# A change to a kernel

A Trainium2 kernel in Tile for eight cores. Each change is traced through the code before it is run; then its result is given, and at the end why.

## The inputs

From the reference program:

~~~python
kernel_name = 'mk_metaformer_d1_conv_nchw384_0df0a3'
~~~

The reference program's inputs, by name, type and shape, before any split over the cores:

~~~text
x: bfloat16 [8, 384, 32, 32]
L0_conv_qkv_w: bfloat16 [384, 1152]
L0_conv_qkv_b: bfloat16 [1152]
L0_conv_proj_w: bfloat16 [384, 384]
L0_conv_proj_b: bfloat16 [384]
L0_conv_mlp_w1: bfloat16 [2, 192]
L0_conv_mlp_b1: bfloat16 [192]
L0_conv_mlp_w2: bfloat16 [192, 8]
L0_conv_mlp_b2: bfloat16 [8]
L0_ffn_W1: bfloat16 [1536, 384]
L0_ffn_b1: bfloat16 [1536]
L0_ffn_W2: bfloat16 [384, 1536]
L0_ffn_b2: bfloat16 [384]
~~~

## The kernel

This version passes the check below.

~~~python
from contextlib import ExitStack
import ml_dtypes
import numpy as np
import concourse.bass as bass
from concourse import mybir
from concourse.libnrt import PhysicalAddress, get_dma_mask_from_physical, logical_to_physical_core_id
F = mybir.dt.float32
B = mybir.dt.bfloat16
ACT = mybir.ActivationFunctionType
ALU = mybir.AluOpType
AX = mybir.AxisListType
ET = mybir.EngineType
LIM = 127.99999
SHIFT = 60.0
SC = 48.0 ** -0.5
def input_shard_spec():
    return {"x": (("core_a", "core_b", "hbm"), None, None, None)}
def fl(ap):
    return ap.rearrange("p a b -> p (a b)")
def _consts():
    u, cc = np.meshgrid(31.0 - np.arange(63), 31.0 - np.arange(64), indexing="ij")
    rel = np.stack([u.reshape(-1), cc.reshape(-1), np.full(4032, 31.0)]).astype(ml_dtypes.bfloat16)
    return rel
def _group_masks():
    p, m = np.arange(128)[:, None], np.arange(12)[None]
    row = m * 128 + p
    m1 = -np.stack([(row // 307 == g) / (307.0 * 384.0) for g in range(5)], 1)
    m2 = -np.stack([(row[:, :3] // 76 == g) / (76.0 * 1536.0) for g in range(5)], 1)
    return np.concatenate([m1.reshape(128, 60), m2.reshape(128, 15)], 1).astype(np.float32)
def kernel(tc, ins, outs):
    nc = tc.nc
    x = ins["x"]
    qkv_w, qkv_b = ins["L0_conv_qkv_w"], ins["L0_conv_qkv_b"]
    proj_w, proj_b = ins["L0_conv_proj_w"], ins["L0_conv_proj_b"]
    mw1, mb1, mw2 = ins["L0_conv_mlp_w1"], ins["L0_conv_mlp_b1"], ins["L0_conv_mlp_w2"]
    W1, b1, W2, b2 = ins["L0_ffn_W1"], ins["L0_ffn_b1"], ins["L0_ffn_W2"], ins["L0_ffn_b2"]
    egrid = nc.dram_tensor("egrid", [8, 4032], B)
    bgrid = nc.dram_tensor("bgrid", [8, 4032], F)
    reld = nc.inline_tensor(_consts(), "reltab")
    idd = nc.inline_tensor(np.eye(128, dtype=np.float32), "ident")
    idbd = nc.inline_tensor(np.eye(128).astype(ml_dtypes.bfloat16), "identb")
    gmd = nc.inline_tensor(_group_masks(), "gmasks")
    pid = nc.sync.partition_id()
    with tc.sbuf_pool(name="c", bufs=1) as c, tc.sbuf_pool(name="w", bufs=2) as w, \
            tc.psum_pool(name="s", bufs=3) as psS, tc.psum_pool(name="pv", bufs=1) as psV, \
            tc.psum_pool(name="mi", bufs=1) as psM, ExitStack() as st:
        early = st.enter_context(ExitStack())
        ep = early.enter_context(tc.sbuf_pool(name="early", bufs=1))
        ms = st.enter_context(tc.manual_schedule(
            engines={ET.PE, ET.Activation, ET.DVE, ET.Pool, ET.SP}))
        ones = c.tile([128, 128], B, name="ones")
        nc.vector.memset(ones[:], 1.0)
        warm = c.tile([128, 512], B, name="warm")
        nc.vector.memset(warm[:], 1.0)
        rel = ep.tile([128, 4032], B, name="rel")
        w1s = c.tile([128, 192], B, name="w1s")
        for g in range(2):
            nc.sync.dma_start(out=w1s[32 * g:32 * g + 2], in_=mw1[:, :])
            nc.sync.dma_start(out=w1s[32 * g + 2:32 * g + 3], in_=mb1[:].unsqueeze(0))
            nc.gpsimd.dma_start(out=rel[32 * g:32 * g + 3], in_=reld[:, :])
        xt = c.tile([128, 3, 1024], B, name="xt")
        xv = x[0].rearrange("(k p) h w -> p k (h w)", p=128)
        for n in range(2):
            nc.scalar.dma_start(out=xt[:, :, n * 512:(n + 1) * 512], in_=xv[:, :, n * 512:(n + 1) * 512])
        nc.scalar.preload_act_table_set("gelu_and_others")
        idb = c.tile([128, 128], B, name="idb")
        nc.sync.dma_start(out=idb[:], in_=idbd[:, :])
        w2b = c.tile([128, 3, 8], B, name="w2b")
        nc.vector.memset(w2b[:], 0.0)
        wraw = c.tile([128, 3, 1152], B, name="wraw")
        nc.sync.dma_start(out=wraw[:], in_=qkv_w[:, :].rearrange("(k p) n -> p k n", p=128))
        nc.sync.dma_start(out=w2b[:, 0], in_=mw2[0:128, :])
        nc.sync.dma_start(out=w2b[0:64, 1], in_=mw2[128:192, :])
        nc.sync.dma_start(out=w2b[64:128, 2], in_=mw2[128:192, :])
        bqb = c.tile([128, 8], B, name="bqb")
        nc.vector.memset(bqb[:], 0.0)
        for hh in range(2):
            nc.sync.dma_start(
                out=bqb[hh * 64:hh * 64 + 48, 0:4],
                in_=qkv_b[0:384].rearrange("(j e d) -> e d j", e=2, d=48)[hh])
        idf = c.tile([128, 128], F, name="idf")
        nc.sync.dma_start(out=idf[:], in_=idd[:, :])
        w1t = c.tile([128, 3, 1536], B, name="w1t")
        nc.sync.dma_start_transpose(out=w1t[:], in_=W1[:, :])
        w2t = c.tile([128, 12, 384], B, name="w2t")
        nc.sync.dma_start_transpose(out=w2t[:], in_=W2[:, :])
        for hh in range(2):
            nc.sync.dma_start(
                out=bqb[hh * 64:hh * 64 + 48, 4:8],
                in_=qkv_b[768:1152].rearrange("(j e d) -> e d j", e=2, d=48)[hh])
        small = c.tile([128, 18], B, name="small")
        nc.sync.dma_start(out=small[:, 0:3], in_=proj_b[:].rearrange("(k p) -> p k", p=128))
        nc.sync.dma_start(out=small[:, 3:6], in_=b2[:].rearrange("(k p) -> p k", p=128))
        nc.sync.dma_start(out=small[:, 6:18], in_=b1[:].rearrange("(k p) -> p k", p=128))
        gmk = c.tile([128, 75], F, name="gmk")
        nc.sync.dma_start(out=gmk[:], in_=gmd[:, :])
        b2r = c.tile([128, 384], B, name="b2r")
        b1r = c.tile([128, 128], B, name="b1r")
        onesf = c.tile([128, 128], F, name="onesf")
        nc.vector.memset(onesf[:], 1.0)
        mhalf = c.tile([128, 4], F, name="mhalf")
        nc.vector.memset(mhalf[:], -0.5)
        w2f = c.tile([128, 3, 32], F, name="w2f")
        nc.vector.memset(w2f[:], 0.0)
        qT = [c.tile([128, 1024], B, name=f"qT{j}") for j in range(4)]
        kT = [c.tile([128, 1024], B, name=f"kT{j}") for j in range(4)]
        vs = [c.tile([128, 8, 2, 64], B, name=f"vs{j}") for j in range(4)]
        wqk = [c.tile([128, 3, 2, 2, 64], B, name=f"wqk{j}") for j in range(4)]
        for j in range(4):
            nc.vector.memset(wqk[j][:, :, :, :, 48:64], 0.0)
            nc.vector.memset(vs[j][:, :, :, 48:64], 1.0)
        wp = c.tile([128, 4, 384], B, name="wp")
        nc.gpsimd.memset(wp[:], 0.0)
        xn = c.tile([128, 3, 1024], B, name="xn", tag="xn")
        hidA = ep.tile([128, 4, 1008], F, name="hidA")
        hidB = ep.tile([128, 2, 1008], F, name="hidB")
        def warmup(ap, n):
            for _ in range(n):
                nc.tensor.matmul(ap, lhsT=ones[:], rhs=warm[:], start=True, stop=True)
        def relmm(i, pre):
            ps = psS.tile([128, 2, 512], F, name="ps", tag="s")
            warmup(ps[:, 0], pre)
            for e in range(1 if i < 4 else 2):
                for m in range(2):
                    g = slice(32 * m, 32 * m + 3)
                    if i < 4:
                        o = i * 1008 + m * 504
                        nc.tensor.matmul(ps[:, m, 0:504], lhsT=w1s[g, 0:128], rhs=rel[g, o:o + 504],
                                         start=True, stop=True)
                    else:
                        o = (2 * e + i - 4) * 1008 + m * 504
                        nc.tensor.matmul(ps[64 * e:64 * e + 64, m, 0:504], lhsT=w1s[g, 128:192],
                                         rhs=rel[g, o:o + 504], start=True, stop=True, skip_group_check=True)
            dst = hidA[:, i] if i < 4 else hidB[:, i - 4]
            nc.scalar.activation(dst.rearrange("p (m f) -> p m f", m=2), ps[:, :, 0:504], ACT.Gelu, scale=1.0 / 31.0)
        gp = []
        def gridmm(kc):
            for m in range(2):
                for q in range(4):
                    hid = hidA[:, q] if kc == 0 else hidB[:, q % 2]
                    nc.tensor.matmul(gp[m][32 * q:32 * q + 32, 0:504], lhsT=w2f[:, 0 if kc == 0 else 1 + q // 2],
                                     rhs=hid[:, m * 504:m * 504 + 504],
                                     start=(kc == 0), stop=(kc == 1), skip_group_check=True)
        def ln_sq(src, n):
            sq = w.tile([128, 3, 512], B, name="sq", tag="sq")
            sl = slice(n * 512, (n + 1) * 512)
            nc.vector.tensor_tensor(sq[:], src[:, :, sl], src[:, :, sl], op=ALU.mult)
            return sq
        def ln_sum(src, n, sq, pool, tag):
            ps = pool.tile([128, 512], F, name="lns", tag=tag)
            for i in range(4):
                for k in range(3):
                    o = n * 512 + i * 128
                    nc.tensor.matmul(ps[:, i:i + 1], lhsT=src[:, k, o:o + 128], rhs=ones[:, 0:1],
                                     start=(k == 0), stop=(k == 2), skip_group_check=True)
            for i in range(4):
                for k in range(3):
                    nc.tensor.matmul(ps[:, 4 + i:5 + i], lhsT=sq[:, k, i * 128:(i + 1) * 128], rhs=ones[:, 0:1],
                                     start=(k == 0), stop=(k == 2), skip_group_check=True)
            return ps
        def ln_small(ps, eps):
            s8 = w.tile([128, 8], F, name="s8", tag="s8")
            nc.vector.tensor_scalar(s8[:], ps[:, 0:8], 1.0 / 384.0, None, op0=ALU.mult)
            hl = w.tile([128, 12], B, name="hl", tag="hl")
            m2 = w.tile([128, 4], F, name="m2", tag="m2")
            nc.vector.tensor_tensor(m2[:], s8[:, 0:4], s8[:, 0:4], op=ALU.mult)
            var = w.tile([128, 4], F, name="var", tag="var")
            nc.vector.tensor_tensor(var[:], s8[:, 4:8], m2[:], op=ALU.subtract)
            nc.vector.tensor_scalar(var[:], var[:], 0.0, eps, op0=ALU.max, op1=ALU.add)
            nc.gpsimd.tensor_tensor(hl[:, 8:12], var[:], mhalf[:], op=ALU.pow)
            nc.vector.tensor_copy(hl[:, 0:4], s8[:, 0:4])
            nc.vector.tensor_tensor(hl[:, 4:8], s8[:, 0:4], hl[:, 0:4], op=ALU.subtract)
            return hl
        def bcol(ap):
            return ap.broadcast_to([128, 128])
        def ln_bm(hl, mb):
            for i in range(4):
                o = mb[:, i * 128:(i + 1) * 128]
                nc.tensor.matmul(o, lhsT=bcol(hl[:, i:i + 1]), rhs=idb[:], start=True, stop=False, skip_group_check=True)
                nc.tensor.matmul(o, lhsT=bcol(hl[:, 4 + i:5 + i]), rhs=idb[:], start=False, stop=True, skip_group_check=True)
        def ln_br(hl, rb):
            for i in range(4):
                nc.tensor.matmul(rb[:, i * 128:(i + 1) * 128], lhsT=bcol(hl[:, 8 + i:9 + i]), rhs=idb[:],
                                 start=True, stop=True, skip_group_check=True)
        def ln_d(src, n, mb):
            d = w.tile([128, 3, 512], B, name="d", tag="d")
            nc.vector.tensor_tensor(d[:], src[:, :, n * 512:(n + 1) * 512], mb.unsqueeze(1).broadcast_to([128, 3, 512]),
                                    op=ALU.subtract)
            return d
        def ln_r(rb, act):
            rs = w.tile([128, 512], B, name="rs", tag="rs")
            if act:
                nc.scalar.activation(rs[:], rb, ACT.Copy)
            else:
                nc.vector.tensor_copy(rs[:], rb)
            return rs
        def ln_m(dst, n, d, rs):
            nc.vector.tensor_tensor(dst[:, :, n * 512:(n + 1) * 512], d[:], rs[:].unsqueeze(1).broadcast_to([128, 3, 512]),
                                    op=ALU.mult)
        def wpad(j):
            for t in range(2):
                nc.gpsimd.tensor_copy(wqk[j][:, :, t, :, 0:48],
                                      wraw[:, :, t * 384 + j * 96:t * 384 + j * 96 + 96].rearrange("p k (e d) -> p k e d", e=2))
        def rev(n):
            hi = 1023 - n * 512
            lo = hi - 512
            return slice(hi, lo if lo >= 0 else None, -1)
        def qk_mm(j, t, n, ps):
            for k in range(3):
                nc.tensor.matmul(ps, lhsT=fl(wqk[j][:, k, t]), rhs=xn[:, k, n * 512:(n + 1) * 512],
                                 start=(k == 0), stop=(k == 2))
        wps = psM.tile([128, 512], F, name="wps", tag="mi")
        warmup(wps[:], 8)
        bqf = c.tile([128, 4], F, name="bqf")
        sq0 = ln_sq(xt, 0)
        sq1 = ln_sq(xt, 1)
        relmm(0, 0)
        relmm(1, 2)
        relmm(2, 2)
        st0 = ln_sum(xt, 0, sq0, psM, "mi")
        hl0 = ln_small(st0, 1e-6)
        relmm(3, 2)
        st1 = ln_sum(xt, 1, sq1, psV, "pv")
        hl1 = ln_small(st1, 1e-6)
        nc.vector.tensor_copy(w2f[:, :, 0:8], w2b[:])
        nc.vector.tensor_copy(bqf[:], bqb[:, 0:4])
        mb0 = psS.tile([128, 2, 512], F, name="mb0", tag="s")
        warmup(mb0[:, 0], 2)
        ln_bm(hl0, mb0[:, 0])
        br0 = psM.tile([128, 512], F, name="br0", tag="mi")
        ln_br(hl0, br0[:])
        d0 = ln_d(xt, 0, mb0[:, 0])
        rs0 = ln_r(br0[:], True)
        ln_m(xn, 0, d0, rs0)
        relmm(4, 2)
        relmm(5, 2)
        wpad(0)
        gp.append(psV.tile([128, 512], F, name="gp0", tag="pv"))
        gp.append(psM.tile([128, 512], F, name="gp1", tag="mi"))
        gridmm(0)
        mb1 = psS.tile([128, 2, 512], F, name="mb1", tag="s")
        ln_bm(hl1, mb1[:, 0])
        br1 = psS.tile([128, 512], F, name="br1", tag="s")
        ln_br(hl1, br1[:])
        d1 = ln_d(xt, 1, mb1[:, 0])
        rs1 = ln_r(br1[:], True)
        nc.scalar.preload_act_table_set("natural_log_exp_and_others")
        gridmm(1)
        kq0 = psS.tile([128, 2, 512], F, name="kq0", tag="s")
        warmup(kq0[:, 0], 1)
        qk_mm(0, 1, 0, kq0[:, 0])
        gm = c.tile([128, 2], F, name="gm")
        for m in range(2):
            nc.vector.tensor_reduce(gm[:, m:m + 1], gp[m][:, 0:504], AX.X, ALU.max)
        nc.vector.tensor_tensor(gm[:, 0:1], gm[:, 0:1], gm[:, 1:2], op=ALU.max)
        ln_m(xn, 1, d1, rs1)
        tp = psS.tile([128, 2, 512], F, name="tp", tag="s")
        nc.tensor.transpose(tp[0:1, 0, 0:128], gm[:, 0:1], idf[:])
        kq0q = psS.tile([128, 512], F, name="kq0q", tag="s")
        qk_mm(0, 0, 0, kq0q[:])
        nc.scalar.activation(kT[0][:, 0:512], kq0[:, 0], ACT.Copy)
        nc.scalar.activation(qT[0][:, rev(0)], kq0q[:], ACT.Identity, bias=bqf[:, 0:1])
        for j in range(1, 4):
            wpad(j)
        smf = c.tile([128, 18], F, name="smf")
        pbf, b2f, b1f = smf[:, 0:3], smf[:, 3:6], smf[:, 6:18]
        for hh in range(2):
            nc.sync.dma_start(
                out=wp[hh * 64:hh * 64 + 48],
                in_=proj_w[:, :].rearrange("(j e d) n -> e d j n", e=2, d=48)[hh])
        early.close()
        att = st.enter_context(ExitStack())
        ptp = att.enter_context(tc.sbuf_pool(name="pt", bufs=20, reuse_waits="tile"))
        ea = att.enter_context(tc.sbuf_pool(name="ea", bufs=1, reuse_waits="tile"))
        E = [ea.tile([128, 2, 63, 32], B, name=f"E{j}") for j in range(4)]
        gr = c.tile([1, 32], F, name="gr")
        gz = c.tile([128, 1], F, name="gz")
        gr4 = c.tile([1, 4, 32], F, name="gr4")
        nbias = c.tile([128, 1], F, name="nbias")
        eg = c.tile([128, 2, 504], B, name="eg")
        def gmax():
            nc.vector.tensor_reduce(gr[:], tp[0:1, 0, 0:128].rearrange("p (q h) -> p h q", q=4), AX.X, ALU.max)
            nc.vector.tensor_copy(gr4[:], gr[:].unsqueeze(1).broadcast_to([1, 4, 32]))
            nc.tensor.matmul(tp[:, 1, 0:1], lhsT=fl(gr4[:]), rhs=onesf[0:1, 0:1], start=True, stop=True)
            nc.vector.tensor_scalar(nbias[:], tp[:, 1, 0:1], -1.0, SHIFT, op0=ALU.mult, op1=ALU.add)
            nc.vector.tensor_copy(gz[:], gp[1][:, 503:504])
            qk(0)
            qk(1)
        def egrid_exp():
            for m in range(2):
                nc.scalar.activation(eg[:, m], gp[m][:, 0:504], ACT.Exp, bias=nbias[:, 0:1])
            for q in range(4):
                (nc.sync if q % 2 else nc.gpsimd).dma_start(out=egrid[:, q * 1008:(q + 1) * 1008],
                                                            in_=fl(eg[32 * q:32 * q + 8]))
            for lo, hi in ((16, 32), (32, 60), (0, 16)):
                for e in range(2):
                    for a in range(4):
                        (nc.gpsimd if lo == 16 and e else nc.sync).dma_start(
                            out=E[0][32 * a:32 * a + 32, e, lo:hi],
                            in_=bass.AP(tensor=egrid, offset=e * 4032 + (a + lo) * 64,
                                        ap=[[1, 32], [64, hi - lo], [1, 32]]))
            for j in range(1, 4):
                for a in range(4):
                    nc.sync.dma_start(
                        out=E[j][32 * a:32 * a + 32].rearrange("p e r w -> p (e r) w")[:, 0:123],
                        in_=bass.AP(tensor=egrid, offset=2 * j * 4032 + a * 64, ap=[[1, 32], [64, 123], [1, 32]]))
        def kq1():
            ps = psS.tile([128, 2, 512], F, name="kq1", tag="s")
            qk_mm(0, 1, 1, ps[:, 0])
            qk_mm(0, 0, 1, ps[:, 1])
            nc.vector.tensor_copy(kT[0][:, 512:1024], ps[:, 0])
            nc.vector.tensor_scalar(qT[0][:, rev(1)], ps[:, 1], bqf[:, 0:1], None, op0=ALU.add)
        def mi_tile(pv):
            if pv:
                return psV.tile([128, 512], F, name="mip", tag="pv")
            return psM.tile([128, 512], F, name="mim", tag="mi")
        def q_proj(j, n, pv=False):
            ps = mi_tile(pv)
            qk_mm(j, 0, n, ps[:])
            if pv:
                return lambda: nc.scalar.activation(qT[j][:, rev(n)], ps[:], ACT.Identity, bias=bqf[:, j:j + 1])
            return lambda: nc.vector.tensor_scalar(qT[j][:, rev(n)], ps[:], bqf[:, j:j + 1], None, op0=ALU.add)
        def k_proj(j, n, pv=False):
            ps = mi_tile(pv)
            qk_mm(j, 1, n, ps[:])
            if pv:
                return lambda: nc.scalar.activation(kT[j][:, n * 512:(n + 1) * 512], ps[:], ACT.Copy)
            return lambda: nc.vector.tensor_copy(kT[j][:, n * 512:(n + 1) * 512], ps[:])
        vtile = []
        def v_proj(j, n, pv=False):
            ps = mi_tile(pv)
            for i in range(4):
                kt = 4 * n + i
                for k in range(3):
                    nc.tensor.matmul(ps[:, i * 96:(i + 1) * 96], lhsT=xn[:, k, kt * 128:(kt + 1) * 128],
                                     rhs=wraw[:, k, 768 + j * 96:864 + j * 96], start=(k == 0), stop=(k == 2),
                                     skip_group_check=True)
            vtile[:] = [ps]
            return lambda: nc.vector.tensor_copy(vs[j][:, 4 * n:4 * n + 4, :, 0:48],
                                                 ps[:, 0:384].rearrange("p (t e d) -> p t e d", t=4, e=2))
        oT = [c.tile([128, 1024], B, name=f"oT{j}") for j in range(4)]
        def norm_a(j, n, pv):
            lr = w.tile([128, 4, 2], F, name="lr", tag="lr")
            ou = w.tile([128, 512], B, name="ou", tag=f"ou{(2 * j + n) % 2}")
            v = pv[:].rearrange("p (q h d) -> p q h d", q=4, h=2)
            nc.vector.reciprocal(lr[:], v[:, :, :, 48])
            nc.vector.tensor_tensor(ou[:].rearrange("p (q h d) -> p q h d", q=4, h=2), v,
                                    lr[:].unsqueeze(3).broadcast_to([128, 4, 2, 64]), op=ALU.mult)
            return ou
        def norm_d(ou, mi=False, to=None):
            rb = mi_tile(not mi) if to is None else to
            for q in range(4):
                nc.tensor.matmul(rb[:, q * 128:(q + 1) * 128], lhsT=ou[:, q * 128:(q + 1) * 128], rhs=idb[:],
                                 start=True, stop=True, skip_group_check=True)
            return rb
        def norm_e(j, n, rb):
            nc.vector.tensor_copy(oT[j][:, rev(1 - n)], rb[:])
        nq = c.tile([128, 4, 2], F, name="nq")
        nqf = c.tile([128, 2], F, name="nqf")
        chk = c.tile([1, 8], F, name="chk")
        flag = c.tile([1, 1], mybir.dt.int32, name="flag")
        def norms_sq(j, i):
            sq = w.tile([128, 1024], B, name=f"nsq{i}", tag=f"nsq{i}")
            src = (qT, kT)[i][j]
            nc.vector.tensor_tensor(sq[:], src[:], src[:], op=ALU.mult)
            nsq[j, i] = sq
        def norms_mm(j, pv=False):
            ps = mi_tile(pv)
            for i, sq in enumerate([nsq.pop((a, b)) for a in (j, j + 1) for b in range(2)]):
                for b in range(8):
                    o = 16 * i + 2 * b
                    nc.tensor.matmul(ps[:, o:o + 2], lhsT=sq[:, b * 128:(b + 1) * 128], rhs=hsel[:],
                                     start=True, stop=True, skip_group_check=True)
            return lambda: nc.vector.tensor_reduce(
                nq[:, j:j + 2].rearrange("p j i -> p (j i)"), ps[:, 0:64].rearrange("p (i f) -> p i f", i=4), AX.X, ALU.max)
        nsq = {}
        def check_a(pv=False):
            nc.vector.tensor_reduce(nqf[:], nq[:].rearrange("p j i -> p i j"), AX.X, ALU.max)
            ps = mi_tile(pv)
            nc.tensor.transpose(ps[0:1, 0:128], nqf[:, 0:1], idf[:])
            nc.tensor.transpose(ps[0:1, 128:256], nqf[:, 1:2], idf[:])
            nc.tensor.transpose(ps[0:1, 256:384], gz[:], idf[:])
            def ev():
                nc.vector.tensor_reduce(chk[:, 0:2], ps[0:1, 0:256].rearrange("p (i f) -> p i f", i=2), AX.X, ALU.max)
                dd = c.tile([1, 8], F, name="dd")
                nc.vector.tensor_tensor(dd[:], gr[:, 0:8], ps[0:1, 288:296], op=ALU.subtract)
                nc.vector.tensor_reduce(chk[:, 2:3], dd[:], AX.X, ALU.max)
                nc.vector.tensor_scalar(chk[:, 3:4], chk[:, 0:1], chk[:, 1:2], SC * SC, op0=ALU.mult, op1=ALU.mult)
                nc.vector.tensor_scalar(chk[:, 2:3], chk[:, 2:3], -1.0, SHIFT + 71.0, op0=ALU.mult, op1=ALU.add)
                nc.vector.tensor_scalar(chk[:, 2:3], chk[:, 2:3], 0.0, None, op0=ALU.max)
                nc.vector.tensor_tensor(chk[:, 4:5], chk[:, 2:3], chk[:, 2:3], op=ALU.mult)
                nc.vector.tensor_scalar(chk[:, 5:6], chk[:, 3:4], 4.0, chk[:, 4:5], op0=ALU.mult, op1=ALU.subtract)
                nc.vector.tensor_scalar(chk[:, 6:7], chk[:, 3:4], -400.0, chk[:, 5:6], op0=ALU.add, op1=ALU.max)
                nc.vector.tensor_scalar(chk[:, 7:8], chk[:, 6:7], 0.0, None, op0=ALU.is_gt)
                nc.vector.tensor_copy(flag[:], chk[:, 7:8])
            return ev
        def check_load():
            flagv.append(nc.values_load(flag[:], engines=(ET.PE, ET.Activation, ET.DVE, ET.Pool, ET.SP), min_val=0, max_val=1))
        flagv = []
        nm1 = c.tile([128, 5], F, name="nm1")
        nm2 = c.tile([128, 5], F, name="nm2")
        gms = c.tile([128, 75], F, name="gms")
        def bin_sums(pv=False):
            ps = mi_tile(pv)
            for m in range(12):
                for k in range(3):
                    nc.tensor.matmul(ps[:, m:m + 1], lhsT=w1t[:, k, m * 128:(m + 1) * 128], rhs=ones[:, 0:1],
                                     start=(k == 0), stop=(k == 2), skip_group_check=True)
            for m in range(3):
                for k in range(12):
                    nc.tensor.matmul(ps[:, 12 + m:13 + m], lhsT=w2t[:, k, m * 128:(m + 1) * 128], rhs=ones[:, 0:1],
                                     start=(k == 0), stop=(k == 11), skip_group_check=True)
            def ev():
                for o, n in ((0, 12), (12, 3)):
                    v = slice(5 * o, 5 * (o + n))
                    nc.vector.tensor_tensor(gms[:, v].rearrange("p (g m) -> p g m", g=5),
                                            gmk[:, v].rearrange("p (g m) -> p g m", g=5),
                                            ps[:, o:o + n].unsqueeze(1).broadcast_to([128, 5, n]), op=ALU.mult)
            return ev
        def bin_means(pv=False):
            ps = mi_tile(pv)
            nc.tensor.matmul(ps[:, 0:75], lhsT=onesf[:], rhs=gms[:], start=True, stop=True)
            def ev():
                nc.vector.tensor_reduce(nm1[:], ps[:, 0:60].rearrange("p (g m) -> p g m", g=5), AX.X, ALU.add)
                nc.vector.tensor_reduce(nm2[:], ps[:, 60:75].rearrange("p (g m) -> p g m", g=5), AX.X, ALU.add)
            return ev
        def bin_apply(wt, g, gs, nm):
            v = wt[:, :, g * gs:(g + 1) * gs]
            nc.scalar.activation(v, v, ACT.Sign, bias=nm[:, g:g + 1])
        def vbias(pv=False):
            ps = mi_tile(pv)
            for m in range(3):
                for j in range(4):
                    nc.tensor.matmul(ps[:, m:m + 1], lhsT=wp[:, j, m * 128:(m + 1) * 128], rhs=bqb[:, 4 + j:5 + j],
                                     start=(j == 0), stop=(j == 3), skip_group_check=True)
            def ev():
                nc.vector.tensor_copy(smf[:], small[:])
                nc.vector.tensor_tensor(pbf, pbf, ps[:, 0:3], op=ALU.add)
            return ev
        t = c.tile([128, 3, 1024], B, name="t")
        tn = c.tile([128, 3, 1024], B, name="tn", tag="xn")
        def proj(n, m, ev=True):
            ps = psS.tile([128, 512], F, name="psp", tag="s")
            sl = slice(n * 512, (n + 1) * 512)
            nc.tensor.matmul(ps[:], lhsT=idb[:], rhs=xt[:, m, sl], start=True, stop=False)
            for j in range(4):
                nc.tensor.matmul(ps[:], lhsT=wp[:, j, m * 128:(m + 1) * 128], rhs=oT[j][:, sl],
                                 start=False, stop=(j == 3))
            if not ev:
                return lambda: nc.scalar.activation(t[:, m, sl], ps[:], ACT.Identity, bias=pbf[:, m:m + 1])
            nc.scalar.activation(t[:, m, sl], ps[:], ACT.Identity, bias=pbf[:, m:m + 1])
        def proj_sq(n, m):
            sl = slice(n * 512, (n + 1) * 512)
            if n not in sq2:
                sq2[n] = w.tile([128, 3, 512], B, name="sq", tag="sq")
            nc.vector.tensor_tensor(sq2[n][:, m], t[:, m, sl], t[:, m, sl], op=ALU.mult)
        l2, sq2 = {}, {}
        def ln2_a(n):
            st_ = ln_sum(t, n, sq2[n], psM, "mi")
            l2[n] = ln_small(st_, 1e-5)
        def ln2_b(n, mid=None):
            mb = psS.tile([128, 2, 512], F, name="mb2", tag="s")
            ln_bm(l2[n], mb[:, 0])
            ev = mid() if mid else None
            br = psV.tile([128, 512], F, name="br2", tag="pv")
            ln_br(l2[n], br[:])
            d = ln_d(t, n, mb[:, 0])
            rs = ln_r(br[:], True)
            if ev:
                ev()
            ln_m(tn, n, d, rs)
        def exact_attention():
            Ef = [E[j][:].rearrange("p e r w -> p (e r w)").bitcast(F) for j in range(4)]
            relx = E[0][:].rearrange("p e r w -> p (e r w)")
            hA = Ef[1][:, 0:1008]
            bgs = Ef[1][:, 1008:2016].rearrange("p (m f) -> p m f", m=2)
            sb = Ef[0][:, 0:1024]
            pe_ = Ef[1][:, 0:1024]
            st_ = w.tile([128, 8], F, name="lr", tag="lr")
            gx = [psV.tile([128, 512], F, name="gx0", tag="pv"), psM.tile([128, 512], F, name="gx1", tag="mi")]
            nc.sync.dma_start(out=relx[0:3], in_=reld[:, :])
            for q in range(4):
                for half in range(2):
                    ch = 128 if half == 0 else 64
                    ps = psS.tile([128, 2, 512], F, name="psx", tag="s")
                    for m in range(2):
                        o = q * 1008 + m * 504
                        nc.tensor.matmul(ps[0:ch, m, 0:504], lhsT=w1s[0:3, half * 128:half * 128 + ch],
                                         rhs=relx[0:3, o:o + 504], start=True, stop=True)
                    nc.scalar.activation(hA[0:ch].rearrange("p (m f) -> p m f", m=2), ps[0:ch, :, 0:504], ACT.Gelu,
                                         scale=1.0 / 31.0)
                    for m in range(2):
                        nc.tensor.matmul(gx[m][32 * q:32 * q + 32, 0:504], lhsT=w2f[0:ch, half],
                                         rhs=hA[0:ch, m * 504:m * 504 + 504], start=(half == 0), stop=(half == 1),
                                         skip_group_check=True)
            for m in range(2):
                nc.vector.tensor_copy(bgs[:, m], gx[m][:, 0:504])
            for q in range(4):
                nc.sync.dma_start(out=bgrid[:, q * 1008:(q + 1) * 1008], in_=fl(bgs[32 * q:32 * q + 8]))
            nc.scalar.preload_act_table_set("natural_log_exp_and_others")
            for h in range(8):
                j, hh = h // 2, h % 2
                r = slice(64 * hh, 64 * hh + 64)
                bw = Ef[2 + h % 2][:, 0:1920].rearrange("p (r w) -> p r w", w=32)
                for a in range(4):
                    nc.sync.dma_start(out=bw[32 * a:32 * a + 32],
                                      in_=bass.AP(tensor=bgrid, offset=h * 4032 + a * 64, ap=[[1, 32], [64, 60], [1, 32]]))
                for qb in range(8):
                    ps = psS.tile([128, 2, 512], F, name="psx", tag="s")
                    for m in range(2):
                        nc.tensor.matmul(ps[:, m], lhsT=qT[j][r, qb * 128:(qb + 1) * 128],
                                         rhs=kT[j][r, m * 512:(m + 1) * 512], start=True, stop=True)
                    nc.vector.scalar_tensor_tensor(sb, in0=fl(ps[:]), scalar=SC, in1=fl(bw[:, 4 * qb:4 * qb + 32]),
                                                   op0=ALU.mult, op1=ALU.add)
                    nc.vector.tensor_reduce(st_[:, 0:1], sb, AX.X, ALU.max)
                    nc.vector.tensor_scalar(st_[:, 1:2], st_[:, 0:1], -1.0, None, op0=ALU.mult)
                    nc.scalar.activation(pe_, sb, ACT.Exp, bias=st_[:, 1:2])
                    nc.vector.tensor_reduce(st_[:, 2:3], pe_, AX.X, ALU.add)
                    nc.vector.reciprocal(st_[:, 3:4], st_[:, 2:3])
                    nc.vector.tensor_scalar(pe_, pe_, st_[:, 3:4], None, op0=ALU.mult)
                    pt_ = psS.tile([128, 2, 512], F, name="ptx", tag="s")
                    for kt in range(8):
                        nc.tensor.transpose(fl(pt_[:])[:, kt * 128:(kt + 1) * 128], pe_[:, kt * 128:(kt + 1) * 128], idf[:])
                    pb = ptp.tile([128, 2, 512], B, name="p")
                    nc.scalar.activation(fl(pb[:]), fl(pt_[:]), ACT.Copy)
                    po = psV.tile([128, 512], F, name="pox", tag="pv")
                    for kt in range(8):
                        nc.tensor.matmul(po[r, 0:128], lhsT=vs[j][:, kt, hh], rhs=fl(pb[:])[:, kt * 128:(kt + 1) * 128], start=(kt == 0), stop=(kt == 7))
                    hi = 1023 - 128 * qb
                    nc.vector.tensor_copy(oT[j][r, hi:(hi - 128 if hi >= 128 else None):-1], po[r, 0:128])
        units = [(j, n, kt) for j in range(4) for n in range(2) for kt in range(8)]
        N = len(units)
        C = N // 2
        fill, dve = {}, {}
        def at(step, f, *a):
            fill.setdefault(step, []).append((f, a))
        def dv(step, f, *a):
            dve.setdefault(step, []).append((f, a))
        at(0, bin_sums)
        at(1, bin_means)
        at(1, v_proj, 0, 0, True)
        at(2, v_proj, 0, 1)
        at(2, q_proj, 1, 0, True)
        at(3, k_proj, 1, 0)
        at(3, k_proj, 1, 1, True)
        at(4, v_proj, 1, 0)
        at(4, v_proj, 1, 1, True)
        at(5, q_proj, 1, 1)
        at(5, vbias, True)
        queue = []
        for j in (2, 3):
            for dl, f, n in ((-1, q_proj, 0), (-1, k_proj, 0), (1 if j == 2 else 0, k_proj, 1), (2 if j == 2 else 0, q_proj, 1), (3, v_proj, 0), (5, v_proj, 1)):
                queue.append((8 * j + dl, 8 * j - 10, f, (j, n)))
        for j, cs in enumerate(((15, 14), (17, 16), (20, 19), (25, 24))):
            for i in range(2):
                dv(cs[i], norms_sq, j, i)
        queue.append((22, 18, norms_mm, (0,)))
        queue.append((26, 26, norms_mm, (2,)))
        queue.append((27, 27, check_a, ()))
        stile, ptile, pvt = {}, {}, {}
        def qk(i):
            j, n, kt = units[i]
            s = psS.tile([128, 2, 512], F, name="s", tag="s")
            qo = 512 * (1 - n)
            for hh in range(2):
                r = slice(64 * hh, 64 * hh + 64)
                nc.tensor.matmul(s[:, hh], lhsT=kT[j][r, kt * 128:(kt + 1) * 128], rhs=qT[j][r, qo:qo + 512],
                                 start=True, stop=True)
            stile[i] = s
        def soft(i):
            p = ptp.tile([128, 2, 512], B, name="p")
            nc.scalar.activation(p[:], stile.pop(i)[:], ACT.Exp, scale=SC)
            ptile[i] = p
        def mult(i):
            j, n, kt = units[i]
            p = ptile[i]
            ro = 4 * kt + 16 * (1 - n)
            ew = E[j][:, :, ro:ro + 16].rearrange("p e a b -> p e (a b)")
            (nc.gpsimd if i % 8 in ((0, 2, 5) if i >= 16 else (0, 4)) and i < N - 5 else nc.vector).tensor_tensor(p[:], p[:], ew, op=ALU.mult)
        def pvm(i):
            j, n, kt = units[i]
            if kt == 0 and (j, n) not in pvt:
                pvt[j, n] = psV.tile([128, 512], F, name="pv", tag="pv")
            pv = pvt[j, n]
            p = ptile.pop(i)
            for q in range(4):
                for hh in range(2):
                    o = 128 * q + 64 * hh
                    nc.tensor.matmul(pv[:, o:o + 64], lhsT=p[:, hh, q * 128:(q + 1) * 128], rhs=vs[j][:, kt, hh],
                                     start=(kt + o == 0), stop=(kt == 7), skip_group_check=True)
        gmax()
        nc.vector.memset(w1t[:, :, 1535:1536], 0.0)
        nc.vector.memset(w2t[:, :, 380:384], 0.0)
        hsel = c.tile([128, 2], B, name="hsel")
        nc.vector.memset(hsel[:], 0.0)
        nc.vector.memset(hsel[0:64, 0:1], 1.0)
        nc.vector.memset(hsel[64:128, 1:2], 1.0)
        MS = 3
        evs, normq, half = [], [], None
        nmul = npv = 0
        mulcy = {}
        cy = 0
        def norm1(j, n, ou):
            rb = norm_d(ou, True)
            return lambda: norm_e(j, n, rb)
        def pv_batch():
            nonlocal npv, half
            if npv < N - 8 and npv + 3 in mulcy and mulcy[npv + 3] < cy - 1 + (2 if cy >= C else 0):
                for i in range(npv, npv + 4):
                    pvm(i)
                npv += 4
                j, n, kt = units[npv - 1]
                if kt == 7 and (j, n) != (3, 0):
                    half = (j, n)
        while cy < C or npv < N - 8 or half or queue:
            if cy < C:
                if cy == 0:
                    egrid_exp()
                soft(2 * cy)
                soft(2 * cy + 1)
                if cy == 0:
                    kq1()
                if cy + 1 < C:
                    qk(2 * cy + 2)
                    qk(2 * cy + 3)
            crossed = half is not None
            if half:
                normq.append((cy + 1, norm1, half + (norm_a(*half, pvt.pop(half)),)))
                half = None
            late = cy >= C - 1
            if not late:
                for f in evs:
                    f()
                evs = []
            for f, a in dve.pop(cy, []):
                f(*a)
            todo = list(range(nmul, min(N, 2 * cy, nmul + (3 if cy < 12 else 4)))) if cy >= MS else []
            for i in todo:
                mult(i)
                mulcy[i] = cy
            nmul += len(todo)
            if late:
                for f in evs:
                    f()
                evs = []
            if not crossed:
                pv_batch()
            for f, a in fill.pop(cy, []):
                evs.append(f(*a))
            if not evs:
                ready = sorted((q for q in queue if q[1] <= cy), key=lambda q: q[0])
                if normq and normq[0][0] <= cy < C - 1 and not (ready and ready[0][0] <= cy + 1):
                    _, f, a = normq.pop(0)
                    evs.append(f(*a))
                elif ready:
                    queue.remove(ready[0])
                    evs.append(ready[0][2](*ready[0][3]))
            if crossed:
                pv_batch()
            cy += 1
        ou0 = norm_a(3, 0, pvt.pop((3, 0)))
        for i in range(nmul, N):
            mult(i)
        for f in evs:
            f()
        check_load()
        left = [a for _, f, a in normq]
        left.insert(0, (3, 0, ou0))
        assert len(left) <= 3
        for g in range(5):
            bin_apply(w1t, g, 307, nm1)
        for b_, src in ((b2r, b2[:]), (b1r, b1[1408:1536])):
            nc.sync.dma_start(out=b_[:], in_=src.unsqueeze(0).broadcast_to(list(b_.shape)))
            nc.gpsimd.tensor_scalar(b_[:], b_[:], 1.0 / 128.0, None, op0=ALU.mult)
        for n in range(2):
            sq2[n] = w.tile([128, 3, 512], B, name="sq", tag="sq")
        def rest():
            ln2_a(0)
            proj(1, 0)
            ln2_b(0, lambda: proj(1, 1, False))
            proj(1, 2)
            for m in range(3):
                proj_sq(1, m)
        with tc.If(flagv[0] > 0) as cmp_:
            exact_attention()
            for g in range(5):
                bin_apply(w2t, g, 76, nm2)
            for m in range(3):
                proj(0, m)
                proj_sq(0, m)
            rest()
        with cmp_.Else():
            pvt[3, 1] = psM.tile([128, 512], F, name="pv31", tag="mi")
            for g in range(4):
                bin_apply(w2t, g, 76, nm2)
            for i in range(npv, N - 5):
                pvm(i)
            for k, (j_, n_, o_) in enumerate(left):
                norm_e(j_, n_, norm_d(o_, to=psS.tile([128, 512], F, name=f"rbs{k}", tag="s")))
            for i in range(N - 5, N - 2):
                pvm(i)
            proj(0, 0)
            proj(0, 1)
            proj_sq(0, 0)
            bin_apply(w2t, 4, 76, nm2)
            for i in range(N - 2, N):
                pvm(i)
            ou = norm_a(3, 1, pvt.pop((3, 1)))
            proj(0, 2)
            rb = norm_d(ou)
            proj_sq(0, 1)
            proj_sq(0, 2)
            norm_e(3, 1, rb)
            rest()
        att.close()
        lt = st.enter_context(tc.sbuf_pool(name="late", bufs=1, reuse_waits="tile"))
        def gscale(mx, tp, tag):
            mx1 = c.tile([128, 1], F, name="mx1" + tag)
            nc.vector.tensor_reduce(mx1[:], mx[:], AX.X, ALU.max)
            nc.tensor.matmul(tp, lhsT=mx1[:, 0:1].broadcast_to([128, 128]), rhs=idq[:], start=False, stop=True)
            g = c.tile([128, 4], F, name="g" + tag)
            nc.vector.tensor_reduce(g[:, 0:1], tp, AX.X, ALU.max)
            nc.vector.reciprocal(g[:, 2:3], g[:, 0:1])
            return g[:, 2:3]
        def geps(tp):
            nc.tensor.matmul(tp, lhsT=onesf[:], rhs=epsq[:], start=True, stop=False)
        idq = lt.tile([128, 128], F, name="idq")
        epsq = lt.tile([128, 128], F, name="epsq")
        limt = lt.tile([128, 1], F, name="limt")
        tl = lt.tile([128, 3, 1024], F, name="tl")
        y = lt.tile([128, 12, 1024], B, name="y")
        mx = c.tile([128, 24], F, name="mx")
        def ffn1(n, m, i):
            pool, tag = (psV, "pv") if i == 0 or (i > 4 and i % 4 == 3) else (psS, "s")
            sl = slice(n * 512, (n + 1) * 512)
            ps = pool.tile([128, 512], F, name="psf", tag=tag)
            last = i == 23
            if last:
                nc.scalar.preload_act_table_set("gelu_and_others")
                nc.tensor.matmul(ps[:], lhsT=b1r[:], rhs=warm[:], start=True, stop=False)
            for k in range(3):
                nc.tensor.matmul(ps[:], lhsT=w1t[:, k, m * 128:(m + 1) * 128], rhs=tn[:, k, sl],
                                 start=(k == 0 and not last), stop=(k == 2))
            if not last:
                nc.scalar.activation(y[:, m, sl], ps[:], ACT.Identity, bias=b1f[:, m:m + 1])
            nc.vector.tensor_reduce(mx[:, 12 * n + m:12 * n + m + 1], ps[:] if last else y[:, m, sl], AX.X, ALU.max, apply_absolute_value=True)
            if last:
                nc.scalar.activation(y[:, m, sl], ps[:], ACT.Copy)
        for m in range(6):
            ffn1(0, m, m)
            if m == 1:
                ln2_a(1)
        ln2_b(1)
        ev57 = lt.tile([128, 3, 3072], B, name="ev57")
        def sends(cc, items):
            for arm in tc.SwitchCoreId([ET.Pool], n=512):
                r = arm.logical % 8
                def phys(q):
                    return logical_to_physical_core_id(arm.logical - r + q, arm.node_id_4, trn_type="TRN2")
                dst = phys(0)
                pa = PhysicalAddress.from_phys(dst)
                total = {}
                if all(q != r for q, *_ in items):
                    cc.wait_entry_barrier(synchronizes=[items[0][1]])
                for q, d_ap, s_ap, k in items:
                    mask = get_dma_mask_from_physical(phys(q), dst)
                    total.setdefault(k, [0, []])
                    total[k][0] += bin(mask).count("1")
                    total[k][1].append(d_ap)
                    if q == r:
                        cc.remote_dma(d_ap, s_ap, remote_sem=cc.sems[k], pid=pa.pnc, routing_id=pa.rid,
                                      dma_engine_mask=mask)
                if r == 0:
                    for k, (n, aps) in total.items():
                        cc.wait_inc(cc.sems[k], n, acquire=aps)
        ev = [lt.tile([128, 4, 512], B, name=f"ev{i}") for i in range(6)]
        cc = st.enter_context(tc.collective(replica_groups=[list(range(8))],
                                            shared_outs=[ev57[:]] + [e[:] for e in ev], sems=7))
        sends(cc, [(5 + r, ev57[:, r], fl(t[:]), 6) for r in range(3)])
        for k in tc.Switch({ET.SP: pid}, 8):
            if k == 0:
                for r in range(3):
                    nc.sync.dma_start(out=outs[0][5 + r].rearrange("(k p) h w -> p k (h w)", p=128),
                                      in_=ev57[:, r].rearrange("p (k f) -> p k f", k=3))
        nc.gpsimd.tensor_scalar(idq[:], idf[:], 1.0 / 128.0, None, op0=ALU.mult)
        nc.gpsimd.memset(epsq[:], 1e-5 / 16384.0)
        nc.gpsimd.memset(limt[:], LIM)
        for m in range(3):
            nc.gpsimd.tensor_scalar(tl[:, m], t[:, m], -LIM, None, op0=ALU.add)
        for i in range(6, 24):
            ffn1(i // 12, i % 12, i)
        gt = psS.tile([128, 2, 512], F, name="gt", tag="s")
        accs = [psS.tile([128, 2, 512], F, name=f"acc{o}", tag="s") for o in range(2)]
        acc = [accs[0][:, 0], accs[1][:, 0], accs[0][:, 1], accs[1][:, 1],
               psV.tile([128, 512], F, name="acc2", tag="pv")[:], psM.tile([128, 512], F, name="acc3", tag="mi")[:]]
        def bias2(i):
            nc.tensor.matmul(acc[i], lhsT=b2r[:, (i // 2) * 128:(i // 2 + 1) * 128], rhs=warm[:], start=True, stop=False)
        geps(gt[:, 0, 0:128])
        bias2(5)
        s1 = gscale(mx, gt[:, 0, 0:128], "1")
        for i in range(5):
            bias2(i)
        warmup(gt[:, 1], 2)
        def ffn2(m, o, n, a=0, b=512):
            nc.tensor.matmul(acc[2 * o + n][:, a:b], lhsT=w2t[:, m, o * 128:(o + 1) * 128],
                             rhs=y[:, m, n * 512 + a:n * 512 + b], start=False, stop=(m == 11))
        for m in range(12):
            for sl in ((slice(0, 256), slice(256, 512), slice(512, 1024)) if m == 0 else (slice(0, 1024),)):
                nc.scalar.activation(y[:, m, sl], y[:, m, sl], ACT.Gelu, scale=s1)
                nc.vector.tensor_scalar(y[:, m, sl], y[:, m, sl], LIM, None, op0=ALU.min)
            if m < 8:
                for n in range(2):
                    for a, b in (((0, 256), (256, 512)) if m + n == 0 else ((0, 512),)):
                        for o in range(3):
                            ffn2(m, o, n, a, b)
        pieces = [(o, n) for o in range(3) for n in range(2)]
        z = [lt.tile([128, 512], F, name=f"z{i}") for i in range(4)]
        ob = [tn[:, o, n * 512:(n + 1) * 512] for o, n in pieces]
        mz = c.tile([128, 6], F, name="mz")
        def zev(i):
            nc.vector.tensor_reduce(mz[:, i:i + 1], acc[i], AX.X, ALU.max, apply_absolute_value=True)
        for i, (o, n) in enumerate(pieces):
            for m in range(8, 12):
                ffn2(m, o, n)
            if i == 2:
                zev(0)
                zev(2)
            if i == 3:
                zev(1)
            if i >= 3:
                zev(i)
        geps(gt[:, 1, 0:128])
        s2 = gscale(mz, gt[:, 1, 0:128], "2")
        for i, (o, n) in enumerate(pieces):
            if i == 0:
                nc.vector.tensor_scalar(z[0][:], acc[0], s2, LIM, op0=ALU.mult, op1=ALU.min)
                nc.vector.scalar_tensor_tensor(ob[0], in0=z[0][:], scalar=-LIM, in1=t[:, 0, 0:512], op0=ALU.max, op1=ALU.add)
                continue
            nc.scalar.activation(z[i % 4][:], acc[i], ACT.Relu, scale=s2, bias=limt[:, 0:1])
            nc.vector.scalar_tensor_tensor(ob[i], in0=z[i % 4][:], scalar=2.0 * LIM, in1=tl[:, o, n * 512:(n + 1) * 512],
                                           op0=ALU.min, op1=ALU.add)
        for grp in ((0, 1), (2, 3), (4, 5)):
            sends(cc, [(r, ev[i][:, r - 1], ob[i], i) for i in grp for r in range(1, 5)])
        for k in tc.Switch({ET.SP: pid}, 8):
            if k == 0:
                for own, i in ((1, 0), (1, 1), (1, 2), (0, 0), (0, 1), (1, 3), (1, 4), (0, 2), (1, 5), (0, 3), (0, 4), (0, 5)):
                    o, n = pieces[i]
                    rows = slice(0, 1) if own else slice(1, 5)
                    dst = outs[0][rows, o * 128:(o + 1) * 128].rearrange("r p h w -> p r (h w)")[:, :, n * 512:(n + 1) * 512]
                    nc.sync.dma_start(out=dst, in_=ob[i].unsqueeze(1) if own else ev[i][:])
~~~

## The check

Each version is built for the chip and then run in the instruction-level simulator with its race detector on. The run must end, and the outputs must be finite and agree with the reference within bounds. A version can fail by a data race, a semaphore race, a deadlock, NaN or inf, wrong values, a read of memory that it has not written, or a refusal by the build. The simulator fills memory that was never written with NaN and refuses most reads of bytes that still belong to an earlier tile. Tile gives a tile its slot at its first write; tiles of one tag take their slots in the order in which the code first writes them, while other ready work may be reordered; a deadlock over slots is found when the kernel is built.

## Change 1, to the kernel above

~~~diff
--- before.py
+++ after.py
@@ -605,10 +605,10 @@
             return lambda: norm_e(j, n, rb)
         def pv_batch():
             nonlocal npv, half
-            if npv < N - 8 and npv + 3 in mulcy and mulcy[npv + 3] < cy - 1 + (2 if cy >= C else 0):
-                for i in range(npv, npv + 4):
+            if npv < N - 8 and npv + 1 in mulcy and max(mulcy[npv], mulcy[npv + 1]) < cy - 1 + (2 if cy >= C else 0):
+                for i in range(npv, npv + 2):
                     pvm(i)
-                npv += 4
+                npv += 2
                 j, n, kt = units[npv - 1]
                 if kt == 7 and (j, n) != (3, 0):
                     half = (j, n)
~~~

### Trace

1. The diff has one hunk, in `pv_batch`.
   - The test changes from `mulcy[npv + 3] < ...` to `npv + 1 in mulcy and max(mulcy[npv], mulcy[npv + 1]) < ...`.
   - The loop and `npv += 4` become 2.
   - Touched: the p tiles (`ptp`, 20 slots), the accumulator `psV` tag "pv" (one slot), the moments at which `half` is set, and where these instructions fall among the others on PE. No shape or operand changes.

2. Mult schedule, from `range(nmul, min(N, 2 * cy, nmul + (3 if cy < 12 else 4)))` with `MS = 3`:
   - cy 3: units 0, 1, 2.
   - cy 4: units 3 to 5.
   - cy 5: units 6 to 8.
   - cy 6: units 9 to 11.
   - cy 7: units 12 and 13, limited by 2*cy = 14; then two a cycle.

   So mulcy[0] = mulcy[1] = 3 and mulcy[3] = 4.

3. First firing. The old test needs mulcy[3] = 4 < cy-1, so cy 6. The new test needs 3 < cy-1, so cy 5. The first accumulation therefore moves one cycle earlier, and then continues at two units a cycle: npv is 2(cy-5) on entry to cycle cy.

4. Are the p slots enough? At the start of cycle cy, pairs up to 2(cy-5) have been consumed, and `soft` brings the count written to 2cy+2. That leaves 12 live p tiles against 20 slots. The read of p by `pvm` follows its `mult` by at least two cycles. This place closes.

5. Does `half` still fire? npv advances in twos, so it reaches 8, 16, ... and `units[npv - 1]` has kt 7 there: cy 8, 12, ..., 28. At npv = 56 the unit is (3, 0) and is excluded as before. That value is reached at cy 32, so the while loop makes one trip with cy = C; `soft` is skipped there and `mult` of 62 and 63 is issued in the loop. The later `range(nmul, N)` is empty and `range(npv, N - 5)` still begins at 56. The unit sets are complete.

6. Who else writes tag "pv" near cycle 5? `at(5, vbias, True)` calls `mi_tile(True)`, which is `psV.tile(..., tag="pv")`, in a pool with `bufs=1`. Inside the cycle, `if not crossed: pv_batch()` comes before `for f, a in fill.pop(cy, [])`. At cy 5 `half` is None, so `crossed` is False.
   - Code order in cy 5 is now: `pvm(0)`, `pvm(1)` writing a fresh `pvt[0, 0]`; then `q_proj(1, 1)` in `psM`; then `vbias` matmuls writing a second tag "pv" tile.
   - In the passing code, cy 5 had only `vbias`; its evacuation ran from `evs` early in cy 6, before `pv_batch` took the slot.

7. When is `pvt[0, 0]` released? Its last accesses are `pvm(2)` through `pvm(7)` (cy 6 to 8), and `norm_a` at cy 9, which reads it with `nc.vector.reciprocal(lr[:], v[:, :, :, 48])` and a multiply. All are emitted after the `vbias` matmuls.

8. Could the scheduler pull `pvm(2)` ahead of `vbias`? The kernel enters `tc.manual_schedule(engines={ET.PE, ET.Activation, ET.DVE, ET.Pool, ET.SP})`, so PE takes the written order. The Trainium skill's PSUM and TensorE pages add that matmuls start and complete in program order, with only weight loads pulled ahead. Hence the chain: `vbias` on PE waits for the slot of `pvt[0, 0]`; that slot needs `norm_a` on DVE; `norm_a` needs `pvm(7)`; `pvm(7)` stands behind `vbias` on PE. The chain is a cycle, and no other slot of the tag exists.

9. Is the earlier step of the tag sound? `v_proj(1, 1, True)` of cy 4 is evacuated by `evs` in cy 5 before the mults and before `pvm(0)`, so `pvt[0, 0]` gets the slot normally. Only the `vbias` handover closes the loop. After cy 5 the queued fills use the default `psM`, and `norm_d(ou, True)` does too; no second conflict appears there.

10. Weighing: p slots, unit coverage and the tail close. The one-slot tag "pv" is requested by `vbias` in the middle of an open accumulation whose remaining matmuls follow on the same in-order engine. This holds on every schedule that keeps the manual order, and slot allocation is decided at build, before any value is computed. The forecast is a deadlock over slots.

Verdict before the run: it deadlocks (chance of passing: 3 in 100).

### Result

The version deadlocked.

~~~text
concourse.bass_interp.DeadlockException: Deadlock detected!
Tile mip_746 (needed by I-747, InstMatmult from kernel.py::434) is waiting for a slot of tag 'pv' of pool 'pv' (bufs=1); all of that tag's slots are held by pv_725.
If the tiles on a line above must be live at the same time, raise bufs= for their tag or give some of them another tag.
Core 0, ins I-748, InstMatmult from kernel.py::434 deadlocked waiting for instruction I-747, InstMatmult from kernel.py::434 to start in instruction I-748
Core 0, ins I-749, InstMatmult from kernel.py::434 deadlocked waiting for instruction I-748, InstMatmult from kernel.py::434 to start in instruction I-749
Core 0, ins I-754, InstMatmult from kernel.py::434 deadlocked waiting for instruction I-750, InstMatmult from kernels/tile_own_a
~~~

## Trying a fix

Steps 6 to 8 found this fault: `mip_746` fits the `vbias` tile, and `pv_725`, holder of the only slot of tag 'pv', fits `pvt[0, 0]`. I-747 waits for that slot. The repair can give `vbias` its slot before the accumulation opens; cycle 0 has it free after `egrid_exp`.

~~~diff
--- before.py
+++ after.py
@@ -547,5 +547,5 @@
         at(4, v_proj, 1, 1, True)
         at(5, q_proj, 1, 1)
-        at(5, vbias, True)
+        at(0, vbias, True)
         queue = []
         for j in (2, 3):
~~~

At cycle 0 the slot's earlier tile is `gp0`, whose last read precedes `vbias`; the evacuation leads cycle 1, before `v_proj(0, 0, True)`. `wp` and `bqb` are loaded by DMAs written earlier, so waiting for them closes no cycle. Recounted, every later queue item precedes its use, twelve p tiles are live of 20, and `left` holds one entry. The remaining risk is an unseen ordering fault in the shifted tail, which looks small. Chance of passing: 90 in 100.

The patched version passed the check.

The run confirms that giving `vbias` its slot at cycle 0 removes the deadlock; the patched version was not run on a chip. The patch cures the fault and keeps the pairs and the start at cycle 5. "the evacuation leads cycle 1" is inexact: it follows `soft`, `qk` and the evacuation of `bin_sums`. Given up is the later place of `vbias`: PE may now wait earlier for `wp`. Queueing `vbias` from cycle 6 in `psM` may be another place to mend; it was not run.

## Why change 1 failed

A tag with `bufs=1` cannot serve a second tile between an accumulation's first write and its last read if that second tile's matmuls stand before the rest of the accumulation on the same in-order engine. The rule comes from the one slot of `psV` and from the written order under `tc.manual_schedule`. Before the change the later first firing protected these lines: `vbias` was evacuated before the accumulation took the slot.

On a chip. The build stops while the instructions are being ordered, so no program exists and nothing reaches a chip.

The trace in hindsight. The forecast was right, and step 8 decided it, with steps 3 and 6 supplying the order inside cy 5. Recounted from the code, these hold: the mult counts, the first firing at cy 5, 12 live p tiles against 20, `half` at cy 8 to 28, and npv = 56 after the trip at cy 32. The message settles that a `mi_tile(True)` tile waits for the accumulator's slot. The trace named no second fault, and the patched version passed without showing one.

To carry over. When a change to a batch threshold starts an accumulation earlier, list the tiles of its one-slot tag around the new first write, and check that no other one is first written after it, on the same in-order engine, ahead of work that the accumulation's last read waits for.
